# A change to a kernel

A Trainium2 kernel in Tile for eight cores. Each change is traced through the code before it is run; then its result is given, and at the end why.

## The inputs

From the reference program:

~~~python
kernel_name = 'mk_hybrid_d1_jaxref_r8_ca2995'
~~~

The reference program's inputs, by name, type and shape, before any split over the cores:

~~~text
L0_attn_a_x: bfloat16 [4, 1024, 128]
L0_attn_a_Wq: bfloat16 [128, 128]
L0_attn_a_Wk: bfloat16 [128, 128]
L0_attn_a_Wv: bfloat16 [128, 128]
L0_attn_a_Wo: bfloat16 [128, 128]
L0_attn_b_Wq: bfloat16 [128, 128]
L0_attn_b_bq: bfloat16 [128]
L0_attn_b_Wk: bfloat16 [128, 128]
L0_attn_b_bk: bfloat16 [128]
L0_attn_b_Wv: bfloat16 [128, 128]
L0_attn_b_bv: bfloat16 [128]
L0_attn_b_Wa: bfloat16 [16, 128]
L0_attn_b_ba: bfloat16 [16]
L0_attn_b_Wb: bfloat16 [16, 128]
L0_attn_b_bb: bfloat16 [16]
L0_attn_b_conv_q: bfloat16 [128, 1, 4]
L0_attn_b_conv_k: bfloat16 [128, 1, 4]
L0_attn_b_conv_v: bfloat16 [128, 1, 4]
L0_attn_b_Wo: bfloat16 [128, 128]
L0_attn_b_bo: bfloat16 [128]
L0_ffn_gate_w: bfloat16 [128, 8]
L0_ffn_w1: bfloat16 [8, 128, 256]
L0_ffn_w2: bfloat16 [8, 256, 128]
L0_ffn_w3: bfloat16 [8, 128, 256]
~~~

## The kernel

This version passes the check below. Parts that the changes do not touch are left out, as marked.

~~~python
import contextlib
import numpy as np
import ml_dtypes
import concourse.bass as bass
import concourse.tile as tile
from concourse import mybir
BF = mybir.dt.bfloat16
F32 = mybir.dt.float32
FP = mybir.dt.float16
ACT = mybir.ActivationFunctionType
OP = mybir.AluOpType
AX = mybir.AxisListType
def input_shard_spec():
    return {"L0_attn_a_x": (("core_a", "core_b"), None, None)}
def _pack(d, dt):
    offs, cols, o = {}, [], 0
    for k, v in d.items():
        offs[k] = (o, v.shape[1])
        cols.append(v)
        o += v.shape[1]
    return np.concatenate(cols, 1).astype(dt), offs
def _constants():
    bf = {"ident": np.eye(128)}
    cb = np.zeros((128, 512))
# ... lines 25 to 28 left out
    bmq = np.zeros((128, 128))
    bmk = np.zeros((128, 128))
# ... lines 31 to 39 left out
    bf["j8z"] = np.concatenate([np.tile(np.eye(8), (16, 1)), np.zeros((128, 8))], 1)
    rep = np.zeros((128, 128))
    rep[:16] = np.kron(np.eye(16), np.ones((1, 8)))
    bf["rep"] = rep
    se = np.zeros((8, 1024))
    for e in range(8):
        se[e, e * 128:(e + 1) * 128] = 1.0
    f = {"ident": np.eye(128), "j8": np.tile(np.eye(8), (16, 1)),
         "mhalf": np.full((128, 8), -0.5), "half": np.full((128, 8), 0.5), "ee": np.full((128, 8), np.e)}
    km = np.zeros((128, 128))
    qv = np.zeros((128, 1))
    kv = np.zeros((128, 1))
    for j in range(4):
        km[32 * j + 8, 32 * j + 9] = -1.0
# ... lines 54 to 63 left out
def kernel(tc, ins, outs):
    nc = tc.nc
    V, S, G, T = nc.vector, nc.scalar, nc.gpsimd, nc.tensor
# ... lines 67 to 71 left out
    EPS = 1e-5
    pid = nc.sync.partition_id()
    half = pid % 2
    es = contextlib.ExitStack()
    cp = es.enter_context(tc.tile_pool(name="const", bufs=1))
    wp = es.enter_context(tc.tile_pool(name="work", bufs=1))
    sp = es.enter_context(tc.tile_pool(name="small", bufs=4))
    x = [wp.tile([128, 4, 128], BF, name="x%d" % i) for i in range(2)]
    xflat = ins["L0_attn_a_x"][:, :, :].rearrange("b s e -> (b s) e")
    nc.sync.dma_start(out=x[0][:], in_=xflat[bass.ds(half * 512, 512), :].rearrange("(p k) e -> p k e", p=128))
    nc.sync.dma_start(out=x[1][:], in_=xflat[bass.ds(512 - half * 512, 512), :].rearrange("(p k) e -> p k e", p=128))
    cst = cp.tile([128, blob.shape[1]], BF, name="cst")
    wa = [cp.tile([128, 128], BF, name="wa%d" % i) for i in range(4)]
    S.dma_start(out=wa[0][:], in_=ins["L0_attn_a_Wq"][:, :])
    S.dma_start(out=cst[:], in_=cb_d[:, :])
    S.dma_start(out=wa[1][:], in_=ins["L0_attn_a_Wk"][:, :])
    cstf = cp.tile([128, fblob.shape[1]], F32, name="cstf")
    S.dma_start(out=cstf[:], in_=fb_d[:, :])
    S.dma_start(out=wa[2][:], in_=ins["L0_attn_a_Wv"][:, :])
    S.dma_start(out=wa[3][:], in_=ins["L0_attn_a_Wo"][:, :])
    def C(k):
        o, n = offs[k]
        return cst[:, o:o + n]
    def CF(k):
        o, n = foffs[k]
        return cstf[:, o:o + n]
    vv = wp.tile([128, 8, 16, 32], FP, name="vv")
    G.memset(vv[:], 1.0)
    Q = nc.sync
    gw = cp.tile([128, 8], BF, name="gw")
    Q.dma_start(out=gw[:], in_=ins["L0_ffn_gate_w"][:, :])
    w1 = cp.tile([128, 8, 256], BF, name="w1")
    w3 = cp.tile([128, 8, 256], BF, name="w3")
    w2 = cp.tile([128, 8, 2, 128], BF, name="w2")
# ... lines 106 to 108 left out
    sele = cp.tile([8, 1024], BF, name="sele")
    Q.dma_start(out=sele[:], in_=se_d[:, :])
    ctab = cp.tile([128, 32], F32, name="ctab")
    Q.dma_start(out=ctab[:], in_=core_d[bass.ds(pid * 128, 128), :])
    wb = cp.tile([128, 4, 128], BF, name="wb")
    for i, k in enumerate(("Wq", "Wk", "Wv", "Wo")):
        Q.dma_start(out=wb[:, i, :], in_=ins["L0_attn_b_" + k][:, :])
    wab = cp.tile([16, 2, 128], BF, name="wab")
    Q.dma_start(out=wab[:, 0, :], in_=ins["L0_attn_b_Wa"][:, :])
    Q.dma_start(out=wab[:, 1, :], in_=ins["L0_attn_b_Wb"][:, :])
    bias_bf = cp.tile([128, 16], BF, name="bias_bf")
# ... lines 120 to 123 left out
    gbias = cp.tile([16, 2], BF, name="gbias")
    Q.dma_start(out=gbias[:, 0:1], in_=ins["L0_attn_b_ba"][:].unsqueeze(1))
    Q.dma_start(out=gbias[:, 1:2], in_=ins["L0_attn_b_bb"][:].unsqueeze(1))
    brow = cp.tile([1, 3, 128], BF, name="brow")
    for i, k in enumerate(("bq", "bk", "bv")):
        Q.dma_start(out=brow[:, i, :], in_=ins["L0_attn_b_" + k][:].unsqueeze(0))
    borow = cp.tile([1, 128], BF, name="borow")
    Q.dma_start(out=borow[:], in_=ins["L0_attn_b_bo"][:].unsqueeze(0))
    ident = C("ident")
    idt = cp.tile([128, 128], FP, name="idt")
    identh = idt[:]
    nident = cp.tile([128, 128], BF, name="nident")
    ones = cp.tile([128, 128], BF, name="ones")
    G.memset(ones[:], 1.0)
    zer = cp.tile([128, 128], BF, name="zer")
    V.memset(zer[:], 0.0)
    def hot(out, n, w=512):
        for _ in range(n):
            T.matmul(out, lhsT=zer[:], rhs=C("cb")[:, 0:w], start=False, stop=True, skip_group_check=True)
    def ln_stats(srcs, tag):
        n = len(srcs)
        mv = sp.tile([128, n, 2], F32, name="mv", tag="mv" + tag, bufs=1)
        st = sp.tile([128, n, 6], F32, name="bst", tag="bst" + tag, bufs=1)
        for k in range(n):
            V.bn_stats(out=st[:, k, :], in_=srcs[k])
        for k in range(n):
            V.bn_aggr(out=mv[:, k, :], in_=st[:, k, :])
        rs = sp.tile([128, n], F32, name="rs", tag="rs" + tag, bufs=1)
        V.tensor_scalar(out=rs[:], in0=mv[:, :, 1], scalar1=EPS, scalar2=None, op0=OP.add)
        G.tensor_tensor(out=rs[:], in0=rs[:], in1=CF("mhalf")[:, 0:n], op=OP.pow)
        return mv, rs
    def ln_apply(mv, rs, srcs, dsts):
        for k in range(len(srcs)):
            V.tensor_scalar(out=dsts[k], in0=srcs[k], scalar1=mv[:, k, 0:1], scalar2=rs[:, k:k + 1],
                            op0=OP.subtract, op1=OP.mult)
    def layernorm(srcs, dsts, tag, mid=None):
        n = len(srcs)
        mv = sp.tile([128, n, 2], F32, name="mv", tag="mv" + tag, bufs=1)
        for k in range(n):
            st = sp.tile([128, 6], F32, name="bst", tag="bst")
            V.bn_stats(out=st[:], in_=srcs[k])
            V.bn_aggr(out=mv[:, k, :], in_=st[:])
        rs = sp.tile([128, n], F32, name="rs", tag="rs" + tag, bufs=1)
        V.tensor_scalar(out=rs[:], in0=mv[:, :, 1], scalar1=EPS, scalar2=None, op0=OP.add)
        G.tensor_tensor(out=rs[:], in0=rs[:], in1=CF("mhalf")[:, 0:n], op=OP.pow)
# ... lines 169 to 173 left out
    x1 = wp.tile([128, 4, 128], F32, name="x1")
    x2 = wp.tile([128, 4, 128], F32, name="x2")
    wbT = cp.tile([128, 3, 128], BF, name="wbT")
    woT = cp.tile([128, 128], BF, name="woT")
    gateT = cp.tile([128, 2, 128], BF, name="gateT")
    bias = cp.tile([128, 16], F32, name="bias")
    gb = cp.tile([128, 2], F32, name="gb")
    dconv = cp.tile([128, 12, 128], BF, name="dconv")
    be8 = cp.tile([128, 8, 128], BF, name="be8")
    gwf = cp.tile([128, 8], F32, name="gwf")
    xn = [wp.tile([128, 4, 128], FP, name="xn%d" % i) for i in range(2)]
    xnT = [wp.tile([128, 512], FP, name="xnT%d" % i) for i in range(2)]
    wqT = wp.tile([128, 512], FP, name="wqT")
    wkT = wp.tile([128, 512], FP, name="wkT")
    wvT = wp.tile([128, 128], BF, name="wvT")
    qT = [wp.tile([128, 512], FP, name="qT%d" % g) for g in range(4)]
    kT = [wp.tile([128, 1024], FP, name="kT%d" % g) for g in range(4)]
    wopad = wp.tile([128, 4, 4, 32], BF, name="wopad")
    wopT = wp.tile([128, 4, 128], BF, name="wopT")
    oT = wp.tile([128, 4, 512], FP, name="oT")
    recs = wp.tile([128, 4, 16], F32, name="recs")
    with tc.tile_pool(name="attA", bufs=1) as ap, tc.psum_pool(name="psA", bufs=1) as pp, \
            tc.manual_schedule(engines={mybir.EngineType.PE, mybir.EngineType.Activation, mybir.EngineType.DVE, mybir.EngineType.Pool}):
        def misc(shape, dt=F32, name="ms"):
            return pp.tile(shape, dt, name=name, tag="ms", bufs=1)
        def pkt():
            return [pp.tile([128, 512], F32, name="pk%d" % i, tag="pk%d" % i, bufs=1) for i in range(2)]
        def idle(n):
            ps = pp.tile([128, 2, 512], F32, name="sc", tag="sc", bufs=2)
            for _ in range(n):
                T.matmul(ps[:, 0, :], lhsT=zer[:], rhs=C("cb"), start=True, stop=True)
        def trans(i, eng):
            pt = pp.tile([128, 4, 128], FP, name="ptr", tag="sc", bufs=2)
            for k in range(4):
                T.transpose(pt[:, k, :], xn[i][:, k, :], identh)
            if eng is S:
                S.copy(out=xnT[i][:], in_=pt[:])
            else:
                V.tensor_copy(out=xnT[i][:], in_=pt[:])
# ... lines 213 to 219 left out
        ps = misc([128, 512])
        T.matmul(ps[:], lhsT=wa[1][:], rhs=C("cb"), start=True, stop=True)
        S.copy(out=wkT[:], in_=ps[:])
        pk = pkt()
        T.matmul(pk[0][:], lhsT=wa[0][:], rhs=C("cb"), start=True, stop=True)
        S.copy(out=wqT[:], in_=pk[0][:])
        idle(7)
        T.matmul(pk[1][:, 0:128], lhsT=wa[2][:], rhs=ident, start=True, stop=True)
        S.copy(out=wvT[:], in_=pk[1][:, 0:128])
# ... lines 229 to 234 left out
        def kbias(g, km):
            pv = misc([128, 1])
            T.matmul(pv[:], lhsT=CF("km"), rhs=km, start=True, stop=True)
            kb = ap.tile([128, 1], F32, name="kb", tag="kb", bufs=2)
            V.tensor_tensor(out=kb[:], in0=pv[:], in1=CF("kvec"), op=OP.add)
            return kb
        def project0():
            r7 = float(1.0 / np.sqrt(7.0))
            sq = ap.tile([128, 3, 512], FP, name="sq", tag="sq", bufs=2)
            km = ap.tile([128, 3], F32, name="km0")
# ... lines 245 to 268 left out
        def project(g):
# ... lines 270 to 274 left out
            sq = ap.tile([128, 3, 512], FP, name="sq", tag="sq", bufs=2)
            s7 = ap.tile([128, 3, 512], FP, name="s7", tag="s7", bufs=2)
            def square(w, p):
                V.tensor_scalar(out=s7[:, w, :], in0=p, scalar1=float(1.0 / 7.0), scalar2=None, op0=OP.mult)
                V.tensor_tensor(out=sq[:, w, :], in0=p, in1=s7[:, w, :], op=OP.mult)
# ... lines 280 to 288 left out
            km = ap.tile([128, 3], F32, name="km", tag="km", bufs=2)
# ... lines 290 to 302 left out
        def values(i):
            ps = misc([128, 512])
            for kt in range(4):
                T.matmul(ps[:, kt * 128:(kt + 1) * 128], lhsT=xnT[i][:, kt * 128:(kt + 1) * 128], rhs=wvT[:], start=True, stop=True)
            pv = ps[:].rearrange("p (t h d) -> p t h d", t=4, d=8)
            V.tensor_copy(out=vv[:, 4 * i:4 * i + 4, :, 0:8], in_=pv)
            V.tensor_tensor(out=vv[:, 4 * i:4 * i + 4, :, 16:24], in0=pv, in1=vv[:, 4 * i:4 * i + 4, :, 0:8], op=OP.subtract)
            yield
            yield
        def prep_wo():
            ps = misc([128, 4, 128])
            for g in range(4):
                T.matmul(ps[:, g, :], lhsT=wopad[:, g, :, :], rhs=ident, start=True, stop=True)
            V.tensor_copy(out=wopT[:], in_=ps[:])
            yield
            yield
        def prep_b():
# ... lines 320 to 336 left out
            gm = ap.tile([128, 8], F32, name="gm")
# ... lines 338 to 340 left out
        CH = 2
# ... lines 342 to 346 left out
        def finish_group(g):
            asb = asbs[g]
            pd = misc([128, 4, 4])
            for k in range(4):
                T.matmul(pd[:, k, :], lhsT=asb[:, k * 128:(k + 1) * 128], rhs=C("selc"), start=True, stop=True)
            V.reciprocal(out=recs[:, g, :], in_=pd[:].rearrange("p a b -> p (a b)"))
            rh = ap.tile([128, 16, 2], BF, name="rh", tag="rh", bufs=2)
            V.tensor_copy(out=rh[:, :, 0], in_=recs[:, g, :])
            V.tensor_tensor(out=rh[:, :, 1], in0=recs[:, g, :], in1=rh[:, :, 0], op=OP.subtract)
            rx = ap.tile([128, 2, 16, 32], BF, name="rx", tag="rx", bufs=2)
            for i in range(2):
                V.tensor_copy(out=rx[:, i], in_=rh[:, :, i].unsqueeze(2).to_broadcast([128, 16, 32]))
            yield
            yield
            pr = misc([128, 4, 128])
            for k in range(4):
                for i in range(2):
                    T.matmul(pr[:, k, :], lhsT=rx[:, i, 4 * k:4 * k + 4, :].rearrange("p a b -> p (a b)"), rhs=ident,
                             start=(i == 0), stop=(i == 1))
            V.tensor_tensor(out=oT[:, g, :], in0=asb[:], in1=pr[:].rearrange("p a b -> p (a b)"), op=OP.mult)
            yield
        def flush(items):
            for (g, kt, j, pt, idx) in items:
                if (kt, j) == (0, 0):
                    av[g] = pp.tile([128, 512], F32, name="av", tag="av", bufs=1)
                T.matmul(av[g][32 * j:32 * j + 32, :], lhsT=vv[:, kt, 4 * g + j, :], rhs=pt[:, idx, :],
                         start=(kt == 0), stop=(kt == 7), tile_position=(0, 32 * j))
                cur[0] = av[g] if (kt, j) != (7, 3) else None
                if (kt, j) == (7, 3):
                    done.append(g)
                    asbs[g] = ap.tile([128, 512], FP, name="asb", tag="asb", bufs=2)
                    V.tensor_scalar(out=asbs[g][:], in0=av[g][:], scalar1=float(2.0 ** -10), scalar2=None, op0=OP.mult)
# ... lines 379 to 381 left out
        def step():
            while bg:
                try:
                    next(bg[0])
                    started[:] = [1]
                    return
                except StopIteration:
                    bg.pop(0)
                    started.clear()
        def late_k():
            late()
            yield
# ... lines 394 to 396 left out
        for ci, c0 in enumerate(range(0, len(units), CH)):
# ... lines 398 to 402 left out
            ps = pp.tile([128, CH, 512], F32, name="sc", tag="sc", bufs=2)
# ... lines 404 to 406 left out
            pt = ap.tile([128, CH, 512], FP, name="pt", tag="pt", bufs=7)
# ... lines 408 to 424 left out
        po = misc([128, 4, 128])
        for k in range(4):
            for g in range(4):
                T.matmul(po[:, k, :], lhsT=oT[:, g, k * 128:(k + 1) * 128], rhs=wopT[:, g, :], start=(g == 0), stop=(g == 3))
            if k % 2:
                V.tensor_tensor(out=x1[:, k - 1:k + 1, :], in0=po[:, k - 1:k + 1, :], in1=x[0][:, k - 1:k + 1, :], op=OP.add)
    good = wp.tile([128, 65], BF, name="good")
    flag = wp.tile([1, 1], mybir.dt.int32, name="flag")
    G.tensor_copy(out=bias[:, 0:3], in_=bias_bf[:, 0:3])
    G.tensor_copy(out=bias[:, 4:16], in_=bias_bf[:, 4:16])
    for i in range(12):
        G.tensor_scalar(out=dconv[:, i, :], in0=ident, scalar1=bias[:, 4 + i:5 + i], scalar2=1.0, op0=OP.mult, op1=OP.mult)
    for e in range(8):
        G.tensor_scalar(out=be8[:, e, :], in0=C("bo"), scalar1=CF("j8")[:, e:e + 1], scalar2=1.0, op0=OP.mult, op1=OP.mult)
    m2 = [cp.tile([128, 2, 8], F32, name="m2_%d" % i) for i in range(4)]
    for m in m2:
        G.memset(m[:], -3.0e38)
    def ffn(xi, write, tag, m2s):
        with tc.tile_pool(name="ffn" + tag, bufs=1) as ap, tc.psum_pool(name="psF" + tag, bufs=1) as pp, \
                tc.manual_schedule(engines={mybir.EngineType.PE, mybir.EngineType.Activation, mybir.EngineType.DVE, mybir.EngineType.Pool}):
            def misc(shape, dt=F32):
                return pp.tile(shape, dt, name="ms", tag="ms", bufs=2)
            xbT = [ap.tile([128, 256], FP, name="xbT%d" % i) for i in range(2)]
            xr = ap.tile([128, 2, 8, 256], FP, name="xr")
# ... lines 449 to 451 left out
            def up(n):
                hf, e = units[n]
                pa = pp.tile([128, 2, 256], F32, name="pa", tag="pa", bufs=2)
                for f in range(2):
                    T.matmul(pa[:, f, :], lhsT=w1[:, e, f * 128:(f + 1) * 128], rhs=xbT[hf][:], start=True, stop=True)
                sa = ap.tile([128, 2, 256], BF, name="sa", tag="sa", bufs=8)
                S.activation(out=sa[:], in_=pa[:], func=ACT.Silu)
                sas[n] = sa
            def pre(hf):
# ... lines 461 to 466 left out
                xfT = ap.tile([128, 256], F32, name="xfT", tag="xfT", bufs=2)
# ... lines 468 to 472 left out
                xf = ap.tile([128, 2, 128], FP, name="xf", tag="xf", bufs=2)
# ... lines 474 to 478 left out
                lg = ap.tile([128, 2, 8], F32, name="lg", tag="lg", bufs=2)
# ... lines 480 to 482 left out
                m8 = ap.tile([128, 2, 8], F32, name="m8", tag="m8", bufs=2)
                rp = ap.tile([128, 2, 8], F32, name="rp", tag="rp", bufs=2)
                for k in range(2):
                    V.max(out=m8[:, k, :], in_=lg[:, k, :])
                d = ap.tile([128, 2], F32, name="d", tag="d", bufs=2)
                V.tensor_tensor(out=d[:], in0=m8[:, :, 1], in1=m8[:, :, 0], op=OP.subtract)
                V.tensor_tensor(out=d[:], in0=d[:], in1=ln[1][:], op=OP.mult)
                ww = ap.tile([128, 2], F32, name="ww", tag="ww", bufs=2)
                G.tensor_tensor(out=ww[:], in0=CF("ee")[:, 0:2], in1=d[:], op=OP.pow)
# ... lines 492 to 495 left out
                is1 = ap.tile([128, 2, 8], F32, name="is1", tag="is1", bufs=2)
                V.tensor_tensor(out=is1[:], in0=lg[:], in1=m8[:, :, 0:1].to_broadcast([128, 2, 8]), op=OP.is_equal)
                sl = ap.tile([128, 2, 8], F32, name="sl", tag="sl", bufs=2)
                V.tensor_scalar(out=sl[:], in0=rp[:], scalar1=-1.0e38, scalar2=None, op0=OP.is_lt)
                yield
                gg = ap.tile([128, 3, 2], F32, name="gg", tag="gg", bufs=2)
# ... lines 502 to 507 left out
                rt = ap.tile([128, 2, 8], FP, name="rt", tag="rt", bufs=2)
# ... lines 509 to 513 left out
                rtT = ap.tile([8, 256], FP, name="rtT", tag="rtT", bufs=2)
# ... lines 515 to 517 left out
            def route(n, E):
                hf, e = units[n]
                pb = pp.tile([128, 2, 256], F32, name="pb", tag="pb", bufs=3)
                for i in range(2):
                    T.matmul(pb[:, i, :], lhsT=sele[:, (e + i) * 128:(e + i + 1) * 128], rhs=rtTs[hf][:], start=True, stop=True)
                xs = xbT[hf][:].unsqueeze(1).to_broadcast([128, 2, 256])
                if E is None:
                    V.tensor_tensor(out=xr[:, hf, e:e + 2, :], in0=xs, in1=pb[:], op=OP.mult)
                else:
                    rb = ap.tile([128, 2, 256], FP, name="rb", tag="rb", bufs=4)
                    S.copy(out=rb[:], in_=pb[:])
                    E.tensor_tensor(out=xr[:, hf, e:e + 2, :], in0=xs, in1=rb[:], op=OP.mult)
            py = pp.tile([128, 4, 128], F32, name="py", tag="py")
            hs = {}
            def down(n):
                hf, e = units[n]
                h = hs.pop(n)
                for k in range(2):
                    for f in range(2):
                        T.matmul(py[:, 2 * hf + k, :], lhsT=h[:, f, k * 128:(k + 1) * 128], rhs=w2[:, e, f, :],
                                 start=(e == 0 and f == 0 and k == 0 and hf == 0), stop=(e == 7 and f == 1), skip_group_check=True)
                if e == 7:
                    write(hf, py[:, 2 * hf:2 * hf + 2, :])
# ... lines 541 to 550 left out
            next(g1)
            route(0, None)
            up(3)
            route(2, V)
            if tag == "1":
                V.tensor_scalar(out=good[:, 0:64], in0=recs[:].rearrange("p a b -> p (a b)"), scalar1=2048.0, scalar2=None, op0=OP.is_le)
            for n, (hf, e) in enumerate(units):
                pb = pp.tile([128, 2, 256], F32, name="pb", tag="pb", bufs=3)
                for f in range(2):
                    T.matmul(pb[:, f, :], lhsT=w3[:, e, f * 128:(f + 1) * 128], rhs=xr[:, hf, e, :], start=True, stop=True)
                h = ap.tile([128, 2, 256], BF, name="h", tag="h", bufs=3)
                if n % 4 == 3:
                    b16 = ap.tile([128, 2, 256], BF, name="b16", tag="b16", bufs=2)
# ... lines 564 to 577 left out
            if tag == "1":
                pg = misc([1, 64])
                T.matmul(pg[:], lhsT=ones[:, 0:1], rhs=good[:, 0:64], start=True, stop=True)
                cnt = ap.tile([1, 1], F32, name="cnt")
                V.tensor_reduce(out=cnt[:], in_=pg[:], op=OP.add, axis=AX.X)
                V.tensor_scalar(out=flag[:], in0=cnt[:], scalar1=float(128 * 64) - 0.5, scalar2=None, op0=OP.is_lt)
    def w1out(hf, py):
        V.tensor_tensor(out=x2[:, 2 * hf:2 * hf + 2, :], in0=py, in1=x1[:, 2 * hf:2 * hf + 2, :], op=OP.add)
    ffn(x1, w1out, "1", m2[0:2])
    def exact_attention():
        with tc.tile_pool(name="exA", bufs=1) as ap, tc.psum_pool(name="psX", bufs=1) as pp:
            bq = ap.tile([128, 2, 128], F32, name="bqf")
            V.tensor_copy(out=bq[:, 0, :], in_=C("bmq"))
            V.tensor_copy(out=bq[:, 1, :], in_=C("bmk"))
            for g in range(4):
                qf = ap.tile([128, 512], F32, name="qf", tag="qf")
                kf = ap.tile([128, 2, 512], F32, name="kf", tag="kf")
                for w, dst, xs in ((wqT, qf[:], xnT[0]), (wkT, kf[:, 0, :], xnT[0]), (wkT, kf[:, 1, :], xnT[1])):
                    ps = pp.tile([128, 512], F32, name="xp", tag="xp", bufs=2)
                    T.matmul(ps[:], lhsT=w[:, g * 128:(g + 1) * 128], rhs=xs[:], start=True, stop=True)
                    s7 = ap.tile([128, 512], F32, name="s7", tag="xs7", bufs=2)
                    V.tensor_scalar(out=s7[:], in0=ps[:], scalar1=float(1.0 / 7.0), scalar2=None, op0=OP.mult)
                    V.tensor_tensor(out=s7[:], in0=ps[:], in1=s7[:], op=OP.mult)
                    V.tensor_copy(out=dst, in_=ps[:])
                    p2 = pp.tile([128, 512], F32, name="xp", tag="xp", bufs=2)
                    T.matmul(p2[:], lhsT=bq[:, 0 if w is wqT else 1, :], rhs=s7[:], start=True, stop=True)
                    V.tensor_tensor(out=dst, in0=p2[:], in1=dst, op=OP.add)
                for j in range(4):
                    for k in range(4):
                        ps = pp.tile([128, 2, 512], F32, name="xs", tag="xs", bufs=1)
                        for i in range(2):
                            T.matmul(ps[:, i, :], lhsT=qf[32 * j:32 * j + 32, k * 128:(k + 1) * 128], rhs=kf[32 * j:32 * j + 32, i, :],
                                     start=True, stop=True, tile_position=(32 * j, 0))
                        st = ap.tile([128, 3], F32, name="st", tag="xst", bufs=2)
                        p2 = ps[:].rearrange("p a b -> p (a b)")
                        V.tensor_reduce(out=st[:, 0:1], in_=p2, op=OP.max, axis=AX.X)
                        sh = ap.tile([128, 1024], F32, name="sh", tag="xsh", bufs=2)
                        V.tensor_scalar(out=sh[:], in0=p2, scalar1=st[:, 0:1], scalar2=None, op0=OP.subtract)
                        S.activation(out=sh[:], in_=sh[:], func=ACT.Exp, scale=0.125)
                        V.tensor_reduce(out=st[:, 1:2], in_=sh[:], op=OP.add, axis=AX.X)
                        V.reciprocal(out=st[:, 2:3], in_=st[:, 1:2])
                        pb = ap.tile([128, 8, 128], FP, name="pb", tag="xpb", bufs=2)
                        V.tensor_scalar(out=pb[:].rearrange("p a b -> p (a b)"), in0=sh[:], scalar1=st[:, 2:3], scalar2=None, op0=OP.mult)
                        pt = pp.tile([128, 8, 128], FP, name="xt", tag="xt", bufs=1)
                        for t in range(8):
                            T.transpose(pt[:, t, :], pb[:, t, :], identh)
                        pT = ap.tile([128, 8, 128], FP, name="pT", tag="xpT", bufs=2)
                        V.tensor_copy(out=pT[:], in_=pt[:])
                        pv = pp.tile([128, 128], F32, name="xv", tag="xv", bufs=1)
                        for t in range(8):
                            T.matmul(pv[32 * j:32 * j + 32, :], lhsT=vv[:, t, 4 * g + j, :], rhs=pT[:, t, :], start=(t == 0), stop=(t == 7),
                                     tile_position=(0, 32 * j))
                        V.tensor_copy(out=oT[32 * j:32 * j + 32, g, k * 128:(k + 1) * 128], in_=pv[32 * j:32 * j + 32, :])
            po = pp.tile([128, 4, 128], F32, name="xo", tag="xo", bufs=1)
            for k in range(4):
                for g in range(4):
                    T.matmul(po[:, k, :], lhsT=oT[:, g, k * 128:(k + 1) * 128], rhs=wopT[:, g, :], start=(g == 0), stop=(g == 3))
            V.tensor_tensor(out=x1[:], in0=po[:], in1=x[0][:], op=OP.add)
        ffn(x1, w1out, "x", m2[0:2])
    fv = nc.values_load(flag[0:1, 0:1], min_val=0, max_val=1)
    with tc.If(fv > 0):
        exact_attention()
    x3 = wp.tile([128, 4, 128], F32, name="x3")
    CC, NT, SG, J = 8, 64, 8, 8
    with tc.tile_pool(name="attB", bufs=1) as ap, tc.psum_pool(name="psB", bufs=1) as pp, \
            tc.manual_schedule(engines={mybir.EngineType.DVE, mybir.EngineType.Pool}):
        def pj(shape=[128, 512], dt=F32):
            return pp.tile(shape, dt, name="pj", tag="pj", bufs=3)
        def pc(shape, dt=F32):
            return pp.tile(shape, dt, name="pc", tag="pc", bufs=2)
        def tok(t):
            return t.rearrange("p (s j t) -> p s j t", s=SG, j=J)
        def col(t):
            return t.rearrange("p (t j s) -> p s j t", t=CC, j=J)
        def tcv(t):
            return t.rearrange("p (t c) -> p t c", t=CC)
        NN = ap.tile([128, NT, 16], BF, name="NN")
        xb = ap.tile([128, 4, 128], FP, name="xb")
# ... lines 656 to 661 left out
        xbT = ap.tile([128, 512], FP, name="xbTb")
        edge = ap.tile([128, 4], FP, name="edge")
        halo = ap.tile([128, 8, 4], FP, name="halo")
        u = ap.tile([128, 3, 515], BF, name="u")
        qkr = [ap.tile([128, 512], F32, name="qkr%d" % i) for i in range(2)]
        qkv = [ap.tile([128, 512], FP if i < 2 else BF, name="qkv%d" % i) for i in range(3)]
        aT = ap.tile([128, 512], F32, name="aT")
        bT = ap.tile([128, 512], F32, name="bT")
        hx = ap.tile([128, 4], FP, name="hx")
        pt = pj([128, 4, 128], FP)
        for k in range(4):
            T.transpose(pt[:, k, :], xb[:, k, :], identh)
        V.tensor_copy(out=edge[:, 0:2], in_=pt[:, 2:4, 127])
        V.tensor_copy(out=edge[:, 2:4], in_=pt[:, 0:2, 0])
        V.tensor_copy(out=xbT[:].rearrange("p (c k) -> p k c", k=4), in_=pt[:])
# ... lines 677 to 680 left out
        flags = ap.tile([128, 2], F32, name="flags")
        V.tensor_reduce(out=flags[:], in_=ctab[:, 0:16].rearrange("p (a b) -> p a b", a=2), op=OP.add, axis=AX.X)
# ... lines 683 to 686 left out
        hp = ap.tile([128, 4, 8], F32, name="hp")
# ... lines 688 to 690 left out
        hs = ap.tile([128, 4], F32, name="hs")
        V.tensor_reduce(out=hs[:], in_=hp[:], op=OP.add, axis=AX.X)
        V.tensor_copy(out=hx[:], in_=hs[:])
        ph = pc([128, 3, 4])
        hu = ap.tile([128, 3, 4], F32, name="hu")
# ... lines 696 to 698 left out
        S.activation(out=hu[:], in_=ph[:], func=ACT.Silu)
        V.tensor_scalar(out=u[:, :, 0:2], in0=hu[:, :, 0:2], scalar1=flags[:, 0:1], scalar2=None, op0=OP.mult)
        V.tensor_scalar(out=u[:, :, 514:515], in0=hu[:, :, 2:3], scalar1=flags[:, 1:2], scalar2=None, op0=OP.mult)
        def conv(i, dst):
            ps = pj()
            for t in range(4):
                T.matmul(ps[:], lhsT=dconv[:, 4 * i + t, :], rhs=u[:, i, t:t + 512], start=(t == 0), stop=(t == 3))
            S.activation(out=col(dst), in_=tok(ps[:]), func=ACT.Silu)
        for i, dst in ((0, aT), (1, bT)):
# ... lines 708 to 713 left out
        X0 = ap.tile([128, CC, NT], F32, name="X0")
        S.copy(out=X0[:].rearrange("p t c -> p (t c)"), in_=qkv[2][:])
        V.tensor_scalar(out=aT[:], in0=aT[:], scalar1=0.5, scalar2=0.5, op0=OP.mult, op1=OP.add)
        dec = ap.tile([128, CC * 576], F32, name="dec")
        def decv(o):
            return dec[:, (CC - 1 - o) * 512:(CC - 1 - o) * 512 + (CC - o) * NT]
        V.tensor_scalar(out=decv(0), in0=bT[:], scalar1=0.5, scalar2=0.5, op0=OP.mult, op1=OP.add)
        nrm = ap.tile([128, 2, 4], F32, name="nrm")
        nhl = ap.tile([128, 2, 2, 4], BF, name="nhl")
        pn = pc([128, 2, 4])
        def norm_a(i):
            sq = ap.tile([128, 512], BF, name="sqb", tag="sqb", bufs=2)
            V.tensor_tensor(out=sq[:], in0=qkr[i][:], in1=qkr[i][:], op=OP.mult)
            for k in range(4):
                T.matmul(pn[:, i, k:k + 1], lhsT=sq[:, k * 128:(k + 1) * 128], rhs=ones[:, 0:1], start=True, stop=True)
        def norm_b(i):
            V.tensor_copy(out=nrm[:, i], in_=pn[:, i])
            G.tensor_tensor(out=nrm[:, i], in0=nrm[:, i], in1=CF("half")[:, 0:4], op=OP.pow)
        def norm_c(i):
            V.tensor_scalar(out=nrm[:, i], in0=nrm[:, i], scalar1=1e-6, scalar2=None, op0=OP.add)
            V.reciprocal(out=nrm[:, i], in_=nrm[:, i])
            V.tensor_copy(out=nhl[:, i, 0], in_=nrm[:, i])
            V.tensor_tensor(out=nhl[:, i, 1], in0=nrm[:, i], in1=nhl[:, i, 0], op=OP.subtract)
            ps = pj([128, 4, 128])
            for k in range(4):
                for w in range(2):
                    T.matmul(ps[:, k, :], lhsT=nhl[:, i, w, k:k + 1].to_broadcast([128, 128]), rhs=ident, start=(w == 0), stop=(w == 1))
            return ps
        def norm_d(i, ps):
            V.tensor_tensor(out=qkv[i][:], in0=qkr[i][:], in1=ps[:].rearrange("p a b -> p (a b)"), op=OP.mult)
        gam = ap.tile([128, 512], F32, name="gam")
        t1 = ap.tile([128, NT, 8], F32, name="t1")
        def decstep(o):
            V.tensor_tensor(out=decv(o), in0=aT[:, o * NT:], in1=decv(o - 1)[:, 0:(CC - o) * NT], op=OP.mult)
        def gamstep(t):
            V.tensor_tensor(out=gam[:, t * NT:(t + 1) * NT], in0=gam[:, (t - 1) * NT:t * NT], in1=aT[:, t * NT:(t + 1) * NT], op=OP.mult)
# ... lines 750 to 759 left out
        V.tensor_copy(out=gam[:, 0:NT], in_=aT[:, 0:NT])
# ... lines 761 to 765 left out
        A = ap.tile([128, CC, 512], FP, name="A")
        X1 = ap.tile([128, CC, NT], FP, name="X1")
        DKK = ap.tile([128, CC, 512], FP, name="DKK")
        QB = ap.tile([128, 8, 512], FP, name="QB")
        prs = {}
        def gram_a(o):
            n = (CC - o) * NT
            pr = ap.tile([128, 512], FP, name="pr", tag="pr", bufs=4)
            V.tensor_tensor(out=pr[:, 0:n], in0=k[:, o * NT:], in1=k[:, 0:n], op=OP.mult)
            ps = pj()
            T.matmul(ps[:, 0:n], lhsT=C("bo"), rhs=pr[:, 0:n], start=True, stop=True)
            prs[o] = ps
        def gram_b(o):
            n = (CC - o) * NT
            V.tensor_tensor(out=A[:, o, 0:n], in0=prs.pop(o)[:, 0:n], in1=decv(o), op=OP.mult)
# ... lines 781 to 785 left out
        V.tensor_tensor(out=X1[:].rearrange("p t c -> p (t c)"), in0=gam[:], in1=k, op=OP.mult)
# ... lines 787 to 793 left out
        def subst(E, Xw, dt, tag):
            for i in range(CC - 1):
                n = CC - 1 - i
                tmp = ap.tile([128, CC - 1, NT], dt, name="tmp", tag="tmp" + tag, bufs=2)
                E.tensor_tensor(out=tmp[:, 0:n], in0=A[:, 1:CC - i, i * NT:(i + 1) * NT],
                                in1=Xw[:, i:i + 1].to_broadcast([128, n, NT]), op=OP.mult)
                E.tensor_tensor(out=Xw[:, i + 1:], in0=Xw[:, i + 1:], in1=tmp[:, 0:n], op=OP.subtract)
        subst(G, X0, F32, "g")
        subst(V, X1, FP, "v")
        W = X1
        DK = ap.tile([128, CC, NT], FP, name="DK")
        V.tensor_tensor(out=DK[:], in0=dec[:].rearrange("p (t x) -> p t x", x=576)[:, :, 0:NT], in1=tcv(k), op=OP.mult)
        TV = ap.tile([128, CC, NT], BF, name="TV")
        MM = ap.tile([128, NT, 8], BF, name="MM")
        W2 = W[:].rearrange("p t c -> p (t c)")
        TV2 = TV[:].rearrange("p t c -> p (t c)")
        def outer(lhs, other, dt):
            acc = pp.tile([128, NT, 8], F32, name="pacc", tag="pacc", bufs=2)
            for e in range(8):
                ps = pj()
                T.matmul(ps[:], lhsT=be8[:, e, :], rhs=lhs, start=True, stop=True)
                if e % 2 == 0:
                    pm = ap.tile([128, 2, CC, NT], dt, name="pm", tag="pm", bufs=3)
                if e in (0, 4):
                    V.tensor_tensor(out=pm[:, e % 2], in0=tcv(ps[:]), in1=other, op=OP.mult)
                else:
                    eb = ap.tile([128, 512], dt, name="eb", tag="eb", bufs=4)
# ... lines 821 to 828 left out
        V.tensor_tensor(out=MM[:], in0=t1[:], in1=acc[:], op=OP.subtract)
        G.tensor_copy(out=TV[:], in_=X0[:])
        EM = [ap.tile([128, SG, 128], BF, name="EM%d" % j) for j in range(J)]
        def expand(dst, src, E=V):
            E.tensor_tensor(out=dst.rearrange("p s (h e) -> p s h e", e=8), in0=src.unsqueeze(2).to_broadcast([128, SG, 16, 8]),
                            in1=C("bo").rearrange("p (h e) -> p h e", e=8).unsqueeze(1).to_broadcast([128, SG, 16, 8]), op=OP.mult)
        def emx(j, E=V):
            expand(EM[j][:], MM[:, j * SG:(j + 1) * SG, :], E)
# ... lines 837 to 839 left out
        V.tensor_copy(out=NN[:, :, 8:16], in_=acc[:])
# ... lines 841 to 849 left out
        po = pp.tile([128, 512], F32, name="po", tag="po", bufs=1)
        def out_a(o, a, b):
            n = (CC - o) * NT
            pr = ap.tile([128, 512], BF, name="pr2", tag="pr", bufs=4)
            V.tensor_tensor(out=pr[:, 0:n], in0=a[:, o * NT:], in1=b[:, 0:n], op=OP.mult)
            ps = pj()
            T.matmul(ps[:, 0:n], lhsT=C("bo"), rhs=pr[:, 0:n], start=True, stop=True)
            prs[o] = ps
        def out_b(o, idm, start, stop):
            n = (CC - o) * NT
            ob = ap.tile([128, 512], BF, name="ob", tag="ob", bufs=3)
            V.tensor_tensor(out=ob[:, 0:n], in0=prs.pop(o)[:, 0:n], in1=DKK[:, o, 0:n], op=OP.mult)
            T.matmul(po[:, o * NT:], lhsT=idm, rhs=ob[:, 0:n], start=start, stop=stop, skip_group_check=True)
        PS = ap.tile([128, 2, SG, 16], BF, name="PS")
# ... lines 864 to 871 left out
        EPt = ap.tile([128, SG, 128], BF, name="EPt")
        EP = ap.tile([128, SG, 128], BF, name="EP")
        Ssg = ap.tile([128, SG + 1, 8], BF, name="Ssg")
# ... lines 875 to 881 left out
        for hf in range(2):
            ps = pp.tile([128, 4, 128], F32, name="pep", tag="pacc", bufs=2)
# ... lines 884 to 889 left out
        def seg_chain(n):
            for s in range(n):
                ps = pc([128, 8])
                T.matmul(ps[:], lhsT=ident, rhs=Pend[:, s, 8:16], start=True, stop=False, skip_group_check=True)
                T.matmul(ps[:], lhsT=EP[:, s, :], rhs=Ssg[:, s, :], start=False, stop=True, skip_group_check=True)
                S.copy(out=Ssg[:, s + 1, :], in_=ps[:])
        seg_chain(SG)
        rec = ap.tile([128, 8, 8], BF, name="rec")
# ... lines 898 to 905 left out
        rpx = ap.tile([128, 8, 8], F32, name="rpx")
        V.tensor_tensor(out=rpx[:], in0=rec[:].rearrange("p r f -> p f r"), in1=ctab[:, 0:8].unsqueeze(1).to_broadcast([128, 8, 8]), op=OP.mult)
        s0 = ap.tile([128, 8], F32, name="s0")
        V.tensor_reduce(out=s0[:], in_=rpx[:], op=OP.add, axis=AX.X)
        V.tensor_copy(out=Ssg[:, 0, :], in_=s0[:])
        seg_chain(SG - 1)
        Sall = ap.tile([128, 8, J, SG], BF, name="Sall")
        z = ap.tile([128, 512], BF, name="z")
        pz = pp.tile([128, 512], F32, name="pz", tag="pacc", bufs=2)
        pzv = pz[:].rearrange("p (t j s) -> p j t s", t=CC, j=J)
        for j in range(J):
# ... lines 917 to 924 left out
            zp = ap.tile([128, 8, CC, SG], BF, name="zp", tag="zp", bufs=3)
# ... lines 926 to 929 left out
        S.copy(out=z[:], in_=pz[:])
        zg = ap.tile([128, 512], BF, name="zg")
        out_a(0, z[:], W2)
        out_a(1, z[:], W2)
        V.tensor_tensor(out=zg[:], in0=pz[:], in1=gam[:], op=OP.mult)
# ... lines 935 to 940 left out
        OT = ap.tile([128, 512], BF, name="OT")
        V.tensor_copy(out=tok(OT[:]), in_=col(po[:]))
        pf = pp.tile([128, 4, 128], F32, name="pf", tag="pacc", bufs=2)
# ... lines 944 to 948 left out
    mine = wp.tile([128, 4, 128], BF, name="mine")
    every = [wp.tile([128, 8, 256], BF, name="every%d" % i) for i in range(2)]
    of = outs[0][:, :, :].rearrange("b s e -> (b s) e").rearrange("(r p k) e -> p r k e", p=128, k=4)
    def w2out(hf, py):
        m = mine[:, 2 * hf:2 * hf + 2, :]
        V.tensor_tensor(out=m, in0=py, in1=x3[:, 2 * hf:2 * hf + 2, :], op=OP.add)
        with tc.collective(replica_groups=[list(range(8))], shared_outs=[every[hf][:]], sems=1) as cc:
            (rv,) = cc.sems
            cc.remote_dma_broadcast_einops(every[hf][:], m.rearrange("p a b -> p (a b)"), remote_sem=rv, repeat="R p f -> S p R f")
            cc.wait_inc(rv, 16, acquire=[every[hf][:]])
        for i in range(2):
            (S if hf and i else nc.sync).dma_start(out=of[:, 4 * i:4 * i + 4, 2 * hf:2 * hf + 2, :].rearrange("p r k e -> p r (k e)"),
                                                   in_=every[hf][:, 4 * i:4 * i + 4, :])
# ... lines 962 to 964 left out
~~~

## The check

Each version is built for the chip and then run in the instruction-level simulator with its race detector on. The run must end, and the outputs must be finite and agree with the reference within bounds. A version can fail by a data race, a semaphore race, a deadlock, NaN or inf, wrong values, a read of memory that it has not written, or a refusal by the build. The simulator fills memory that was never written with NaN and refuses most reads of bytes that still belong to an earlier tile. Tile gives a tile its slot at its first write; tiles of one tag take their slots in the order in which the code first writes them, while other ready work may be reordered; a deadlock over slots is found when the kernel is built.

## Change 1, to the kernel above

~~~diff
--- before.py
+++ after.py
@@ -45,7 +45,7 @@
     for e in range(8):
         se[e, e * 128:(e + 1) * 128] = 1.0
     f = {"ident": np.eye(128), "j8": np.tile(np.eye(8), (16, 1)),
-         "mhalf": np.full((128, 8), -0.5), "half": np.full((128, 8), 0.5), "ee": np.full((128, 8), np.e)}
+         "mhalf": np.full((128, 8), -0.5), "half": np.full((128, 8), 0.5), "ee": np.full((128, 8), np.e), "one": np.ones((128, 1))}
     km = np.zeros((128, 128))
     qv = np.zeros((128, 1))
     kv = np.zeros((128, 1))
@@ -192,6 +192,9 @@
     wopT = wp.tile([128, 4, 128], BF, name="wopT")
     oT = wp.tile([128, 4, 512], FP, name="oT")
     recs = wp.tile([128, 4, 16], F32, name="recs")
+    good = wp.tile([128, 64], BF, name="good")
+    ngood = wp.tile([128, 1], F32, name="ngood")
+    flag = wp.tile([1, 1], mybir.dt.int32, name="flag")
     with tc.tile_pool(name="attA", bufs=1) as ap, tc.psum_pool(name="psA", bufs=1) as pp, \
             tc.manual_schedule(engines={mybir.EngineType.PE, mybir.EngineType.Activation, mybir.EngineType.DVE, mybir.EngineType.Pool}):
         def misc(shape, dt=F32, name="ms"):
@@ -349,13 +352,17 @@
             pd = misc([128, 4, 4])
             for k in range(4):
                 T.matmul(pd[:, k, :], lhsT=asb[:, k * 128:(k + 1) * 128], rhs=C("selc"), start=True, stop=True)
-            V.reciprocal(out=recs[:, g, :], in_=pd[:].rearrange("p a b -> p (a b)"))
+            V.tensor_scalar(out=recs[:, g, :], in0=pd[:].rearrange("p a b -> p (a b)"), scalar1=float(2.0 ** -12), scalar2=None, op0=OP.max)
+            V.reciprocal(out=recs[:, g, :], in_=recs[:, g, :])
             rh = ap.tile([128, 16, 2], BF, name="rh", tag="rh", bufs=2)
             V.tensor_copy(out=rh[:, :, 0], in_=recs[:, g, :])
             V.tensor_tensor(out=rh[:, :, 1], in0=recs[:, g, :], in1=rh[:, :, 0], op=OP.subtract)
             rx = ap.tile([128, 2, 16, 32], BF, name="rx", tag="rx", bufs=2)
             for i in range(2):
                 V.tensor_copy(out=rx[:, i], in_=rh[:, :, i].unsqueeze(2).to_broadcast([128, 16, 32]))
+            if g == 3:
+                V.tensor_scalar(out=good[:], in0=recs[:].rearrange("p a b -> p (a b)"), scalar1=2048.0, scalar2=None, op0=OP.is_le, op1=OP.add,
+                                accum_out=ngood[:])
             yield
             yield
             pr = misc([128, 4, 128])
@@ -422,14 +429,89 @@
             step()
         for _ in finish_group(3):
             pass
-        po = misc([128, 4, 128])
-        for k in range(4):
-            for g in range(4):
-                T.matmul(po[:, k, :], lhsT=oT[:, g, k * 128:(k + 1) * 128], rhs=wopT[:, g, :], start=(g == 0), stop=(g == 3))
-            if k % 2:
-                V.tensor_tensor(out=x1[:, k - 1:k + 1, :], in0=po[:, k - 1:k + 1, :], in1=x[0][:, k - 1:k + 1, :], op=OP.add)
-    good = wp.tile([128, 65], BF, name="good")
-    flag = wp.tile([1, 1], mybir.dt.int32, name="flag")
+        for h in range(2):
+            po = pp.tile([128, 2, 128], F32, name="po", tag="pk%d" % h, bufs=1)
+            for k in range(2):
+                for g in range(4):
+                    T.matmul(po[:, k, :], lhsT=oT[:, g, (2 * h + k) * 128:(2 * h + k + 1) * 128], rhs=wopT[:, g, :], start=(g == 0), stop=(g == 3))
+            if h == 0:
+                pg = misc([1, 1])
+                T.matmul(pg[:], lhsT=ngood[:], rhs=CF("one"), start=True, stop=True)
+                V.tensor_scalar(out=flag[:], in0=pg[:], scalar1=float(128 * 64) - 0.5, scalar2=None, op0=OP.is_lt)
+            V.tensor_tensor(out=x1[:, 2 * h:2 * h + 2, :], in0=po[:], in1=x[0][:, 2 * h:2 * h + 2, :], op=OP.add)
+    def exact_attention():
+        with tc.tile_pool(name="exA", bufs=1) as ap, tc.psum_pool(name="psX", bufs=1) as pp:
+            def xp(shape=[128, 512]):
+                return pp.tile(shape, F32, name="xp", tag="xp", bufs=2)
+            bq = ap.tile([128, 2, 128], F32, name="bqf")
+            V.tensor_copy(out=bq[:, 0, :], in_=C("bmq"))
+            V.tensor_copy(out=bq[:, 1, :], in_=C("bmk"))
+            wf = ap.tile([128, 2, 512], F32, name="wf")
+            xfT = ap.tile([128, 2, 512], F32, name="xfT")
+            for i in range(2):
+                ps = xp()
+                T.matmul(ps[:], lhsT=wa[i][:], rhs=C("cb"), start=True, stop=True)
+                V.tensor_copy(out=wf[:, i, :], in_=ps[:])
+                xf = ap.tile([128, 4, 128], F32, name="xf%d" % i)
+                xs = [x[i][:, k, :] for k in range(4)]
+                ln_apply(*ln_stats(xs, "x%d" % i), xs, [xf[:, k, :] for k in range(4)])
+                ps = xp([128, 4, 128])
+                for k in range(4):
+                    T.transpose(ps[:, k, :], xf[:, k, :], CF("ident"))
+                V.tensor_copy(out=xfT[:, i, :], in_=ps[:].rearrange("p a b -> p (a b)"))
+            qk = ap.tile([128, 3, 512], F32, name="qk")
+            s7 = ap.tile([128, 512], F32, name="xs7")
+            wg = ap.tile([128, 2, 128], F32, name="wg")
+            qs = ap.tile([128, 128], F32, name="qs")
+            vs = ap.tile([128, 8, 4, 32], FP, name="vs")
+            with tc.For_i(0, 4) as g:
+                V.tensor_copy(out=vs[:], in_=vv[:, :, bass.ds(g * 4, 4), :])
+                V.tensor_copy(out=wg[:], in_=wf[:, :, bass.ds(g * 128, 128)])
+                for w in range(3):
+                    ps = xp()
+                    T.matmul(ps[:], lhsT=wg[:, min(w, 1), :], rhs=xfT[:, w // 2, :], start=True, stop=True)
+                    V.tensor_scalar(out=s7[:], in0=ps[:], scalar1=float(1.0 / 7.0), scalar2=None, op0=OP.mult)
+                    V.tensor_tensor(out=s7[:], in0=ps[:], in1=s7[:], op=OP.mult)
+                    V.tensor_copy(out=qk[:, w, :], in_=ps[:])
+                    p2 = xp()
+                    T.matmul(p2[:], lhsT=bq[:, min(w, 1), :], rhs=s7[:], start=True, stop=True)
+                    V.tensor_tensor(out=qk[:, w, :], in0=p2[:], in1=qk[:, w, :], op=OP.add)
+                with tc.For_i(0, 4) as k:
+                    V.tensor_copy(out=qs[:], in_=qk[:, 0, bass.ds(k * 128, 128)])
+                    for j in range(4):
+                        ps = pp.tile([128, 2, 512], F32, name="xs", tag="xs", bufs=1)
+                        for i in range(2):
+                            T.matmul(ps[:, i, :], lhsT=qs[32 * j:32 * j + 32, :], rhs=qk[32 * j:32 * j + 32, 1 + i, :],
+                                     start=True, stop=True, tile_position=(32 * j, 0))
+                        st = ap.tile([128, 3], F32, name="st", tag="xst", bufs=2)
+                        p2 = ps[:].rearrange("p a b -> p (a b)")
+                        V.tensor_reduce(out=st[:, 0:1], in_=p2, op=OP.max, axis=AX.X)
+                        sh = ap.tile([128, 1024], F32, name="sh", tag="xsh", bufs=2)
+                        V.tensor_scalar(out=sh[:], in0=p2, scalar1=st[:, 0:1], scalar2=None, op0=OP.subtract)
+                        S.activation(out=sh[:], in_=sh[:], func=ACT.Exp, scale=0.125)
+                        V.tensor_reduce(out=st[:, 1:2], in_=sh[:], op=OP.add, axis=AX.X)
+                        V.reciprocal(out=st[:, 2:3], in_=st[:, 1:2])
+                        pb = ap.tile([128, 8, 128], FP, name="pb", tag="xpb", bufs=2)
+                        V.tensor_scalar(out=pb[:].rearrange("p a b -> p (a b)"), in0=sh[:], scalar1=st[:, 2:3], scalar2=None, op0=OP.mult)
+                        pt = pp.tile([128, 8, 128], FP, name="xt", tag="xt", bufs=1)
+                        for t in range(8):
+                            T.transpose(pt[:, t, :], pb[:, t, :], identh)
+                        pT = ap.tile([128, 8, 128], FP, name="pT", tag="xpT", bufs=2)
+                        V.tensor_copy(out=pT[:], in_=pt[:])
+                        pv = pp.tile([128, 128], F32, name="xv", tag="xv", bufs=1)
+                        for t in range(8):
+                            T.matmul(pv[32 * j:32 * j + 32, :], lhsT=vs[:, t, j, :], rhs=pT[:, t, :],
+                                     start=(t == 0), stop=(t == 7), tile_position=(0, 32 * j))
+                        V.tensor_copy(out=oT[32 * j:32 * j + 32, bass.ds(g, 1), bass.ds(k * 128, 128)].rearrange("p a d -> p (a d)"),
+                                      in_=pv[32 * j:32 * j + 32, :])
+            po = pp.tile([128, 4, 128], F32, name="xo", tag="xo", bufs=1)
+            for k in range(4):
+                for g in range(4):
+                    T.matmul(po[:, k, :], lhsT=oT[:, g, k * 128:(k + 1) * 128], rhs=wopT[:, g, :], start=(g == 0), stop=(g == 3))
+            V.tensor_tensor(out=x1[:], in0=po[:], in1=x[0][:], op=OP.add)
+    fv = nc.values_load(flag[0:1, 0:1], min_val=0, max_val=1)
+    with tc.If(fv > 0, preferred_fallthrough_block=False):
+        exact_attention()
     G.tensor_copy(out=bias[:, 0:3], in_=bias_bf[:, 0:3])
     G.tensor_copy(out=bias[:, 4:16], in_=bias_bf[:, 4:16])
     for i in range(12):
@@ -552,8 +634,6 @@
             route(0, None)
             up(3)
             route(2, V)
-            if tag == "1":
-                V.tensor_scalar(out=good[:, 0:64], in0=recs[:].rearrange("p a b -> p (a b)"), scalar1=2048.0, scalar2=None, op0=OP.is_le)
             for n, (hf, e) in enumerate(units):
                 pb = pp.tile([128, 2, 256], F32, name="pb", tag="pb", bufs=3)
                 for f in range(2):
@@ -575,68 +655,9 @@
                 if n >= 1:
                     down(n - 1)
             down(15)
-            if tag == "1":
-                pg = misc([1, 64])
-                T.matmul(pg[:], lhsT=ones[:, 0:1], rhs=good[:, 0:64], start=True, stop=True)
-                cnt = ap.tile([1, 1], F32, name="cnt")
-                V.tensor_reduce(out=cnt[:], in_=pg[:], op=OP.add, axis=AX.X)
-                V.tensor_scalar(out=flag[:], in0=cnt[:], scalar1=float(128 * 64) - 0.5, scalar2=None, op0=OP.is_lt)
     def w1out(hf, py):
         V.tensor_tensor(out=x2[:, 2 * hf:2 * hf + 2, :], in0=py, in1=x1[:, 2 * hf:2 * hf + 2, :], op=OP.add)
     ffn(x1, w1out, "1", m2[0:2])
-    def exact_attention():
-        with tc.tile_pool(name="exA", bufs=1) as ap, tc.psum_pool(name="psX", bufs=1) as pp:
-            bq = ap.tile([128, 2, 128], F32, name="bqf")
-            V.tensor_copy(out=bq[:, 0, :], in_=C("bmq"))
-            V.tensor_copy(out=bq[:, 1, :], in_=C("bmk"))
-            for g in range(4):
-                qf = ap.tile([128, 512], F32, name="qf", tag="qf")
-                kf = ap.tile([128, 2, 512], F32, name="kf", tag="kf")
-                for w, dst, xs in ((wqT, qf[:], xnT[0]), (wkT, kf[:, 0, :], xnT[0]), (wkT, kf[:, 1, :], xnT[1])):
-                    ps = pp.tile([128, 512], F32, name="xp", tag="xp", bufs=2)
-                    T.matmul(ps[:], lhsT=w[:, g * 128:(g + 1) * 128], rhs=xs[:], start=True, stop=True)
-                    s7 = ap.tile([128, 512], F32, name="s7", tag="xs7", bufs=2)
-                    V.tensor_scalar(out=s7[:], in0=ps[:], scalar1=float(1.0 / 7.0), scalar2=None, op0=OP.mult)
-                    V.tensor_tensor(out=s7[:], in0=ps[:], in1=s7[:], op=OP.mult)
-                    V.tensor_copy(out=dst, in_=ps[:])
-                    p2 = pp.tile([128, 512], F32, name="xp", tag="xp", bufs=2)
-                    T.matmul(p2[:], lhsT=bq[:, 0 if w is wqT else 1, :], rhs=s7[:], start=True, stop=True)
-                    V.tensor_tensor(out=dst, in0=p2[:], in1=dst, op=OP.add)
-                for j in range(4):
-                    for k in range(4):
-                        ps = pp.tile([128, 2, 512], F32, name="xs", tag="xs", bufs=1)
-                        for i in range(2):
-                            T.matmul(ps[:, i, :], lhsT=qf[32 * j:32 * j + 32, k * 128:(k + 1) * 128], rhs=kf[32 * j:32 * j + 32, i, :],
-                                     start=True, stop=True, tile_position=(32 * j, 0))
-                        st = ap.tile([128, 3], F32, name="st", tag="xst", bufs=2)
-                        p2 = ps[:].rearrange("p a b -> p (a b)")
-                        V.tensor_reduce(out=st[:, 0:1], in_=p2, op=OP.max, axis=AX.X)
-                        sh = ap.tile([128, 1024], F32, name="sh", tag="xsh", bufs=2)
-                        V.tensor_scalar(out=sh[:], in0=p2, scalar1=st[:, 0:1], scalar2=None, op0=OP.subtract)
-                        S.activation(out=sh[:], in_=sh[:], func=ACT.Exp, scale=0.125)
-                        V.tensor_reduce(out=st[:, 1:2], in_=sh[:], op=OP.add, axis=AX.X)
-                        V.reciprocal(out=st[:, 2:3], in_=st[:, 1:2])
-                        pb = ap.tile([128, 8, 128], FP, name="pb", tag="xpb", bufs=2)
-                        V.tensor_scalar(out=pb[:].rearrange("p a b -> p (a b)"), in0=sh[:], scalar1=st[:, 2:3], scalar2=None, op0=OP.mult)
-                        pt = pp.tile([128, 8, 128], FP, name="xt", tag="xt", bufs=1)
-                        for t in range(8):
-                            T.transpose(pt[:, t, :], pb[:, t, :], identh)
-                        pT = ap.tile([128, 8, 128], FP, name="pT", tag="xpT", bufs=2)
-                        V.tensor_copy(out=pT[:], in_=pt[:])
-                        pv = pp.tile([128, 128], F32, name="xv", tag="xv", bufs=1)
-                        for t in range(8):
-                            T.matmul(pv[32 * j:32 * j + 32, :], lhsT=vv[:, t, 4 * g + j, :], rhs=pT[:, t, :], start=(t == 0), stop=(t == 7),
-                                     tile_position=(0, 32 * j))
-                        V.tensor_copy(out=oT[32 * j:32 * j + 32, g, k * 128:(k + 1) * 128], in_=pv[32 * j:32 * j + 32, :])
-            po = pp.tile([128, 4, 128], F32, name="xo", tag="xo", bufs=1)
-            for k in range(4):
-                for g in range(4):
-                    T.matmul(po[:, k, :], lhsT=oT[:, g, k * 128:(k + 1) * 128], rhs=wopT[:, g, :], start=(g == 0), stop=(g == 3))
-            V.tensor_tensor(out=x1[:], in0=po[:], in1=x[0][:], op=OP.add)
-        ffn(x1, w1out, "x", m2[0:2])
-    fv = nc.values_load(flag[0:1, 0:1], min_val=0, max_val=1)
-    with tc.If(fv > 0):
-        exact_attention()
     x3 = wp.tile([128, 4, 128], F32, name="x3")
     CC, NT, SG, J = 8, 64, 8, 8
     with tc.tile_pool(name="attB", bufs=1) as ap, tc.psum_pool(name="psB", bufs=1) as pp, \
~~~

### Trace

1. Hunks in order.
 - `_constants`: f32 entry `"one"`, [128,1].
 - Before attA: `good` becomes [128,64] BF, `ngood` [128,1] F32 is new, and `flag` moves up; all in pool `wp`.
 - `finish_group`: `recs` gets a max with 2^-12, then an in-place reciprocal. For g == 3 there is an `is_le` with `accum_out=ngood`.
 - Tail of attA: `po` is split over tags `pk0` and `pk1`; `pg` [1,1] is on tag `ms`; `flag` is written there.
 - `exact_attention` moves before the FFN, is recomputed from `x` in F32, and uses two nested `For_i` loops. The `values_load` and `If` move with it.
 - `ffn`: the `good` and `flag` code is removed. The old `exact_attention`, its inner `ffn(..., "x", ...)` and the old `If` are removed.

2. `"one"`. `_pack` records `(o, v.shape[1])`, so later keys shift by one column, and `CF` reads offsets by name. `cstf` is sized from `fblob.shape[1]`. A shift of 4 bytes keeps fp32 alignment. `fb_d` lies in left-out lines; the packing itself is by name. Nothing breaks.

3. `recs`. The first instruction reads `pd` in PSUM, [128,16], and writes `recs[:, g, :]`, [128,16] F32. The second reads and writes the same SBUF bytes elementwise. Could the clamp hide a bad row? A denominator below 2^-12 becomes 2^-12, whose reciprocal is 4096, and 4096 <= 2048 is false, so the row still counts as bad. A denominator of 2^-11 or more is untouched. The clamp also removes an inf from a zero denominator. Values on the good path are unchanged.

4. `good` and `ngood`. The `is_le` gives 1.0 or 0.0 over 64 columns, and the accumulated value is at most 64, held in F32. `good` is BF, and 0 and 1 are exact there. With `scalar2=None`, `op1=OP.add` can only name the reduction for `accum_out`. Are all four groups of `recs` written? `oT[:, g]` for every g was needed by the old `po` directly after `finish_group(3)`, and each `oT[:, g]` is written later in the same generator than `recs[:, g]`. DVE order is manual, so groups 0 to 2 precede. `ngood` is written by this instruction before `pg` reads it. The old column 64 of `good` has no printed user; the printed reads were 0:64, and they are removed.

5. PSUM in psA. `sc` takes 2 slots of 2 banks, 4 in all; `pk0` and `pk1` take 1 each; `ms` 1; `av` 1. That is 8, the whole PSUM. The new `po` tiles are [128,2,128] F32, 1 KiB, inside an existing bank, so no new tag appears and the total stays 8.

6. Could slot order on `pk0`, `pk1` and `ms` lock? PE order at the end: `pr` matmuls, `po` h=0 (8 matmuls), `pg`, `po` h=1 (8). DVE order: `oT` for g=3, `flag`, `x1` h=0, `x1` h=1. `po` h=0 waits for the last reader of the old `pk0`, which belongs to a projection already traced (the last ones partly left out), and for `oT`. `pg` waits for `pr`'s reader, the `oT` product, which precedes `flag` on DVE. `flag` waits on `pg`, and `pg` waits on nothing later than `oT`. `po` h=1 needs only `pk1`. No cycle forms.

7. Accumulation in `po`. For h=0, k=0: g=0 starts, g=3 stops; then k=1 starts in the same bank. The Trainium skill says a start clears written bits of the whole bank but not data; the k=0 group is already complete, so its sums stay. Columns for h=1: `(2*1+k)*128` gives 256 and 384. `x1` slices are 0:2 and 2:4, so all four are covered.

8. `pg`: lhsT `ngood` [128,1] F32 and rhs [128,1] F32 give [1,1], the sum of 128 counts. All good is 8192; 8192 < 8191.5 is false, so `flag` is 0. One bad entry gives 8191 and `flag` is 1. `kbias` already uses an F32 pair of the same form. DVE reads PSUM and writes int32 in SBUF, then `values_load` reads `flag[0:1, 0:1]`. The writer exists under that name.

9. Operands of `exact_attention`. `wa[0]`, `wa[1]` against `C("cb")` repeat the matmuls of `wqT` and `wkT`. `xfT` is the F32 layernorm of `x[i]`, transposed with `CF("ident")`, F32 in and out, 4 × 128 × 4 = 2048 bytes, one bank. For w=0,1,2: `min(w,1)` is 0,1,1 and `w//2` is 0,0,1, that is, Wq·x0, Wk·x0, Wk·x1, the same three as before. `rhs=qk[..., 1+i, :]` takes keys 1 and 2. `ln_stats` returns `mv, rs`, and the star call fills `ln_apply`'s four parameters in order.

10. PSUM in psX: `xp` 2, `xs` 2, `xt` 1 (8×128×2 bytes = 2 KiB), `xv` 1, `xo` 1; total 7 of 8. For `xs`, row tiles j=0 to 3 share banks, but with `bufs=1` each j's tile needs the former one's readers finished, so two row tiles never write at once.

11. Loops. g=0: `vs` copies heads 0..3 and `wg` columns 0..127. g=3: heads 12..15 and columns 384..511, within 16 and 512. k=3: columns 384..511 of `qk[:, 0]`. Only DVE copies use the register offsets; the matmuls use static `vs`, `wg`, `qs`. The write `oT[32j:32j+32, ds(g,1), ds(k*128,128)]` flattens a dimension of count 1 with 128 contiguous elements, [32,128] against `pv` [32,128]. Does the merge of a count-1 dimension with step 512 hold? Mathematically it does; the builder's own treatment is not printed. Partition comes from dim 0 only.

12. Tiles `qk`, `s7`, `wg`, `qs`, `vs` are named outside the loops and first written inside, each before its read in the same trip: `wg` before the `ps` matmul, `qs` before `xs`, `vs` before `pv`. `oT` is fully written over g, j, k: 4×4×4 blocks of 32×128. Each also holds the fast path's values beforehand.

13. Ordering with what follows. The branch writes only `oT`, `x1` and private tiles. `ffn(x1, w1out, "1", ...)` now comes after it, so it reads the corrected `x1`, and the rerun with tag "x" is unnecessary. `flag` no longer depends on the FFN. Removed waits are those of `pg`, `cnt` and the second `ffn`; no remaining line reads `cnt`. `bias`, `dconv`, `be8` and `m2` are written after the `If` and first needed later; the branch reads none of them. `x3` and attB read only the corrected `x2` chain.

14. SBUF. exA is about 1+4+4+4+6+2+1+0.5+2+8+4+4 = 40.5 KiB. attB, at the same nesting level, holds `dec` 18, `A` 8, `DKK` 8, `QB` 8, `EM` 16 and more, so the peak is not set by exA. `ngood` and the small tiles of the two `ln_stats` calls add little.

15. Weighing. The fast path changes only the place of `po`, the clamp and the flag, and all close. The riskiest new access is the dynamic store to `oT`, closed by `.rearrange("p a d -> p (a d)")` over a count of 1 and by g, k staying in range; the keyword `preferred_fallthrough_block` and loops nested in an `If` remain builder behaviour. No printed line yields a race, an unwritten read or wrong numbers, so a pass is forecast, with a build refusal as the main remaining risk.

Verdict before the run: it passes the check (chance of passing: 77 in 100).

### Result

The version deadlocked.

~~~text
concourse.bass_interp.DeadlockException: Deadlock detected!
Tile x1_165 (needed by I-1054, InstTensorTensor from kernel.py::441) is waiting for a slot of tag 'x1' (without tag= or offset=, a tile's tag is its name) of pool 'work' (bufs=1); all of that tag's slots are held by x1_106.
If the tiles on a line above must be live at the same time, raise bufs= for their tag or give some of them another tag.
Core 0, ins I-1064, InstTensorTensor from kernel.py::441 deadlocked waiting for instruction I-1054, InstTensorTensor from kernel.py::441 to start in instruction I-1064
Core 0, ins I-1066, BassTilePoolBoundary (release boundary of pool psA) from kernel.py::198 deadlocked waiting for instruction I-1054, InstTensorTensor from kernel.py::441 to complete in instruction I-1066
Core 0, ins I-1066, BassTilePoolBoundary (release boundary of pool psA) from kernel.py::198 deadlocked waiting for instruction I-1064, InstTensorTensor from kernel.py::441 to complete in instruction I-1066
Core 0, ins I-1082, BassTileConditionalBlock from kernel.py::513 deadlocked waiting for instruction I-1064, InstTensorTensor from kernel.py::441 to complete in instruction I-1082
Core 0, ins I-1082, BassTileConditionalBlock from kernel.py::513 deadlocked waiting for instruction I-1066, BassTilePoolBoundary (release boundary of pool psA) from kernel.py::198 to complete in instruction I-1082
Core 0, ins I-1082, BassTileConditionalBlock from kernel.py::513 deadlocked waiting for instruction I-1054, InstTensorTensor from kernel.py::441 to complete in instruction I-1082
Core 0, ins I-1386, BassTilePoolBoundary (alloc boundary of pool ffn1) from kernel.py::525 deadlocked waiting for instruction I-1355, BassTilePoolBoundary (release boundary of pool exA) from kernel.py::443 to complete in instruction I-1386
[cut]
~~~

## Trying a fix

Tile x1_165, first written by I-1054 (line 441), waits for the single slot of tag 'x1' in pool 'work', held by x1_106. The code gives that name twice: `name="x%d" % i` names the input tile `x[1]` "x1", and `x1 = wp.tile(..., name="x1")` repeats it. Before the change, the last printed need for `x[1]` was the early layernorm, so the slot came free. Now `xs = [x[i][:, k, :] for k in range(4)]` reads `x[1]` inside the If, block I-1082, which waits for I-1054 and I-1064, the `x1` writes. The slot needs the block, and the block needs the slot. The message is cut after I-1386. Both tiles must be live, so the residual gets its own name; bufs=2 would spend an oversized slot. No other printed names in that pool collide.

~~~diff
--- before.py
+++ after.py
@@ -172,5 +172,5 @@
             V.tensor_scalar(out=dsts[k], in0=srcs[k], scalar1=mv[:, k, 0:1], scalar2=rs[:, k:k + 1],
                             op0=OP.subtract, op1=OP.mult)
-    x1 = wp.tile([128, 4, 128], F32, name="x1")
+    x1 = wp.tile([128, 4, 128], F32, name="x1res")
     x2 = wp.tile([128, 4, 128], F32, name="x2")
     wbT = cp.tile([128, 3, 128], BF, name="wbT")
~~~

With its own tag, the residual takes a slot at I-1054 without waiting for the branch's reads of `x[1]`, so the cycle opens. The shared slot was 2 KiB per partition; separate slots need 1 KiB and 2 KiB, so the work pool grows by 1 KiB, likely within reach of attB. What the deadlock may have hidden is the build of nested `For_i` loops inside the If, the dynamic store to `oT`, and the slots of tiles written within the loops. Chance of passing: 80 in 100.

The patched version passed the check.

The pass confirms that a separate tag opens the cycle; both tiles are now live at once, for 1 KiB more per partition, and no part of the change is given up. Renaming the input tiles would do as well. "the last printed need for `x[1]` was the early layernorm" guesses at left-out lines: no layernorm call on `x[1]` is printed. The output does not show whether the If was taken, and the patched version was not run on a chip.

## Why change 1 failed

A tile's tag is its name when neither `tag=` nor `offset=` is given, as the message says, and Python variables play no part in it here, since these tiles are given `name=`. With `bufs=1`, the second tile of a tag takes its slot only after all uses of the first. Before the change the branch used `xnT` and `x[0]`, and no printed line read `x[1]` after the first write of `x1`.

On a chip. The build stops while the instructions are being ordered, so no program exists and nothing reaches a chip.

The trace in hindsight. Step 9 met the read, "F32 layernorm of `x[i]`", and checked shapes and parameters but not which slot holds `x[1]` at that point. The two names that clash were both in printed lines.

Step 6 ended "No cycle forms" after tracing `pk0`, `pk1` and `ms` only; for those three tags nothing in the message contradicts it, but the `x1` instructions that it lists also need an SBUF slot, and the cycle runs through that one. Step 13 followed `x1`'s value through the branch and counted what the branch writes, not which tile's life its reads extend.

Step 15 named the `oT` store as the riskiest access; the patched version keeps it and passes. Its claim that the fast-path changes "all close" is false, since the `x1` addition cannot start, and its closing list of faults leaves out a deadlock.

The recounts hold: 8 banks in step 5, 7 in step 10, 40.5 KiB in step 14.

To carry over. When a change moves or adds a use of an early tile past the first write of another tile, compare their tags, including names made by formatting such as `"x%d"`, within the same pool. With `bufs=1`, a shared tag means that the second tile's first write waits for every use of the first; if one of those uses must itself wait for that write, the build deadlocks.
